# Mixture-of-experts feed-forward with LoRA and scan, followed by time mixing

A Trainium2 kernel in raw Bass, and a series of changes to it. Each change is traced through the code, then its result is given.

The kernel handles four groups of 512 rows, two sequences each, as four row tiles; each group passes through eight experts, a scan branch and a time-mixing stage. SP and ACT load data, ACT rounds each of 37 weight matrices into `w_hi`, and DVE or Pool subtracts that from `w_raw` to give `w_lo`, so that the PE can multiply with high and low parts. Three full sets at four bytes an element would take 227,328 bytes per partition, more than the roughly 208 KiB that the Trainium skill's "SBUF — State Buffer" page leaves usable, so `w_lo` lies over `w_raw` and each split works in place. Eight PSUM banks carry the products, and DVE accumulates expert outputs in `acc`. Only counted semaphores order the engines: `need` waits for `vector_low_ready` or `pool_low_ready`, `down_added` marks each half of an expert's sum, and `Chain` waits after each linked DVE instruction.

## The inputs

The reference program's inputs, by name, type and shape:

~~~text
L0_attn_x: float32 [8, 256, 256]
L0_attn_W: float32 [256, 256]
L0_attn_lam_logit: float32 [4]
L0_attn_eta: float32 [4]
L0_attn_gamma: float32 [256]
L0_attn_beta: float32 [256]
L0_ffn_Wg: float32 [8, 256, 256]
L0_ffn_Wu: float32 [8, 256, 256]
L0_ffn_Wd: float32 [8, 256, 256]
L0_ffn_Ga: float32 [2, 256, 64]
L0_ffn_Gb: float32 [2, 64, 256]
L0_ffn_Ua: float32 [2, 256, 64]
L0_ffn_Ub: float32 [2, 64, 256]
L0_ffn_Da: float32 [2, 256, 64]
L0_ffn_Db: float32 [2, 64, 256]
L0_ffn_Wr: float32 [256, 8]
L0_ffn_temperature: float32 [1]
L1_attn_Wr: float32 [256, 256]
L1_attn_Wk: float32 [256, 256]
L1_attn_Wv: float32 [256, 256]
L1_attn_Wo: float32 [256, 256]
L1_attn_decay: float32 [256]
L1_attn_gn_weight: float32 [256]
L1_attn_gn_bias: float32 [256]
L1_ffn_gate_w: float32 [8, 256]
L1_ffn_expert_w: float32 [8, 256, 256]
L1_ffn_expert_b: float32 [8, 256]
~~~

## The kernel

This version passes the check below. Parts that the changes do not touch are left out, as marked.

~~~python
import math
from contextlib import ExitStack
import numpy as np
import concourse.bass as bass
from concourse import mybir
from concourse.alu_op_type import AluOpType as ALU
F32 = mybir.dt.float32
F32R = mybir.dt.float32r
I32 = mybir.dt.int32
U32 = mybir.dt.uint32
ACT = mybir.ActivationFunctionType
AX = mybir.AxisListType
P = 128
BATCH, TIME, D = 8, 256, 256
E = 8
RANK = 64
LORA = 6
KC = D // P
GB = 2
GT = GB * TIME
TILES = GT // P
GROUPS = BATCH // GB
SCAN_STEP = 5
SCANS = 4
PAIRS = E // 2
JOBS = PAIRS * TILES
BIAS_ROWS = (0, 32, 64)
BIAS_K = 96
LN_EPS = 1e-5
GN_EPS = 1e-5
CENTER = 1.0 / math.e
LOWER = 0.5 - math.log(4.0 / 3.0)
LOWER_LOGIT = math.log(LOWER / (1.0 - LOWER))
ORDER = (2, 3, 4, 5, 6, 7, 0, 1)
NAMES = [f"gate{ORDER[0]}", f"up{ORDER[0]}"]
for _s in range(1, E):
    NAMES += [f"gate{ORDER[_s]}", f"up{ORDER[_s]}", f"down{ORDER[_s - 1]}"]
    if _s == SCAN_STEP:
        NAMES += ["mix"]
NAMES += [f"down{ORDER[E - 1]}", "r", "k", "v"] + [f"expert{_e}" for _e in range(E)] + ["o"]
WHERE = {name: n for n, name in enumerate(NAMES)}
MATS = len(NAMES)
WHOLE = slice(0, TILES)
HALVES = (slice(0, TILES // 2), slice(TILES // 2, TILES))
LORA_NAMES = ("gate0", "up0", "gate1", "up1", "down0", "down1")
CHUNKS = ((0, 1), (1, 2), (2, 4), (4, 5), (5, 8), (8, 10), (10, 13), (13, 17), (17, 21), (21, 25), (25, 28),
          (28, 32), (32, 36), (36, 37))
CHUNK_OF = {n: c for c, (first, end) in enumerate(CHUNKS) for n in range(first, end)}
assert sorted(CHUNK_OF) == list(range(MATS))
HIGH_BY = (7, 10, 14, 19, 23, 30, 34, MATS)
VECTOR_LOW = (0, 1, 28, 29, 32, 33)
POOL_LOW = tuple(n for n in range(MATS) if n not in VECTOR_LOW)
WARMUPS = 20
SMALL = 2 * KC * E + 2 * SCANS + 1 + 3 * KC
class Chain:
    def __init__(self, eng, sem):
        self.eng, self.sem, self.count = eng, sem, 0
    def __call__(self, instruction):
        self.count += 1
        instruction.then_inc(self.sem, 1)
        self.eng.wait_ge(self.sem, self.count)
def build(nc, x, weights, lora_gu, lora_down, small, bias, gamma_row, beta_row, out):
    ctx = ExitStack()
    with ctx:
        def sb(name, shape, dt=F32):
            return ctx.enter_context(nc.sbuf_tensor(name, shape, dt))
        def sem(name):
            return ctx.enter_context(nc.semaphore(name))
# ... lines 69 to 121 left out
        mv1 = sb("mv1", [P, TILES, 2])
        rstd1 = sb("rstd1", [P, TILES])
        stats_g = sb("stats_g", [P, GB, KC * 6])
        mv_g = sb("mv_g", [P, GB, 2])
        mean_g = sb("mean_g", [P, GB])
        spread_g = sb("spread_g", [P, GB])
        rstd_g = sb("rstd_g", [P, GB])
        gain_g = sb("gain_g", [P, KC, GB])
        shift_g = sb("shift_g", [P, KC, GB])
        newton = sb("newton", [P, 3, TILES])
        logit0 = sb("logit0", [P, TILES, E])
        th0 = sb("th0", [P, TILES, E])
        dist = sb("dist", [P, TILES, E])
        zone = sb("zone", [P, TILES, E])
        th_e = sb("th_e", [P, 2, TILES, E])
        den_e = sb("den_e", [P, 2, TILES, E])
        halves = den_e[:, :, :, :].rearrange("p a (u v) e -> p (a u) v e", v=2)
        top_v = sb("top_v", [P, TILES, 8])
        top_i = sb("top_i", [P, TILES, 8], U32)
# ... lines 141 to 151 left out
        G0, U0, G1, U1, D0, D1, M0, M1 = [
            ctx.enter_context(nc.psum_tensor(n, [P, 512], F32))
            for n in ("G0", "U0", "G1", "U1", "D0", "D1", "M0", "M1")]
        GU = [G0, U0, G1, U1]
        DN = [D0, D1]
        MT = [M0, M1]
        LORA_PS = [M0, M1, M0, M1, M0, M1]
        LORA_FACTORS = [(gu_factors, 0), (gu_factors, 0), (gu_factors, RANK), (gu_factors, RANK),
# ... lines 160 to 237 left out
        def at(g, per, n):
            return g * per + n
        def w_at(tile, name, k, cols=slice(0, D)):
            return tile[:, WHERE[name], k, cols]
        def load_x(eng, g, half):
            rows = x[bass.ds(g * GT + half * 2 * P, 2 * P), :]
            eng.dma_start(xres[:, 2 * half:2 * half + 2, :], rows.rearrange("(t p) d -> p t d", p=P))\
                .then_inc(x_loaded[half], 16)
        def halves_of(bank):
            return bank[:, :].rearrange("p (n d) -> p n d", n=2)
        block = ctx.enter_context(nc.Block())
        @block.sync
        def _(sp):
            def load_chunk(c):
                first, end = CHUNKS[c]
                sp.dma_start(w_raw[:, first:end, :], weights[:, first:end, :]).then_inc(chunk_loaded[c], 16)
            def load_gu(e):
                rows = slice(e * RANK, (e + 1) * RANK)
                sp.dma_start(gu_factors[rows, :, :], lora_gu[rows, :, :]).then_inc(lora_gu_loaded[e], 16)
            sp.sem_inc(stored, 16 * TILES)
            sp.sem_inc(result_ready, TILES)
            load_x(sp, 0, 0)
            for c in range(5):
                load_chunk(c)
            load_gu(0)
            for c in range(5, 7):
                load_chunk(c)
            load_gu(1)
            sp.dma_start(down_factors[:, :, :], lora_down[:, :, :]).then_inc(lora_down_loaded, 16)
            sp.wait_ge(bias_made, 1)
            for row in BIAS_ROWS:
                sp.dma_start(bias_raw[row:row + E, :], bias[:, :]).then_inc(bias_loaded, 16)
            for c in range(7, len(CHUNKS)):
                load_chunk(c)
            sp.wait_ge(toep_made, 1)
            sp.dma_start(gamma[:, :], gamma_row[:, :].partition_broadcast(P)).then_inc(gamma_loaded, 16)
            def group(g):
                for t in range(TILES):
                    sp.wait_ge(result_ready, at(g, TILES, t + 1) + TILES)
                    sp.dma_start(out[bass.ds(g * GT + t * P, P), :], ln[:, t, :]).then_inc(stored, 16)
            for g in range(GROUPS):
                group(g)
            sp.wait_ge(stored, 16 * TILES * (GROUPS + 1))
        @block.gpsimd
        def _(pool):
            nc.gpsimd.memset(ident[:, :], 0.0).then_inc(const_made, 1)
            nc.gpsimd.iota(expert_id[:, :], pattern=[[1, E]], base=0, channel_multiplier=0,
                           allow_small_or_imprecise_dtypes=True).then_inc(const_made, 1)
            nc.gpsimd.memset(carry_gain[:, 0, :], 0.0).then_inc(const_made, 1)
            nc.gpsimd.memset(bias_raw[:, :], 0.0).then_inc(bias_made, 1)
            pool.wait_ge(const_made, 3)
            nc.gpsimd.affine_select(out=ident[:, :], in_=ident[:, :], compare_op=ALU.not_equal, fill=1.0,
                                    base=0, pattern=[[-1, P]], channel_multiplier=1).then_inc(const_made, 1)
            nc.gpsimd.affine_select(out=carry_gain[:, 0, :], in_=carry_gain[:, 0, :],
                                    compare_op=ALU.not_equal, fill=1.0, base=0, pattern=[[-1, TIME]],
                                    channel_multiplier=1).then_inc(const_made, 1)
            def add_beta(g):
                pool.wait_ge(xn_ready, at(g, 2, 2))
                pool.wait_ge(xn_act_ready, at(g, 2, 2))
                for t in range(TILES):
                    last = nc.gpsimd.tensor_tensor(xres[:, t, :], xres[:, t, :], beta[:, :], ALU.add)
                last.then_inc(beta_added, 1)
            def split_low(first, end):
                for n in range(first, end):
                    pool.wait_ge(high_ready, n + 1)
                    flat = w_lo[:, n, :, :].rearrange("p k d -> p (k d)")
                    nc.gpsimd.tensor_tensor(flat, w_raw[:, n, :],
                                            w_hi[:, n, :, :].rearrange("p k d -> p (k d)").bitcast(F32),
                                            ALU.subtract).then_inc(pool_low_ready, 1)
            pool.wait_ge(beta_loaded, 16)
            add_beta(0)
            split_low(2, 4)
            pool.wait_ge(toep_made, 1)
            split_low(4, 7)
            pool.wait_ge(mid_ready, at(0, 2 * E, 2 * 1 + 2))
            split_low(7, 8)
            pool.wait_ge(routed, 1)
            split_low(8, 14)
            pool.wait_ge(mid_ready, at(0, 2 * E, 2 * 4 + 1))
            split_low(14, 17)
            pool.wait_ge(xn_ready, at(1, 2, 2))
            split_low(17, 28)
            pool.wait_ge(bias_loaded, 16 * 3)
            nc.gpsimd.tensor_copy(bias_w[:, :], bias_raw[0:BIAS_K, :]).then_inc(bias_made, 1)
            pool.wait_ge(bias_made, 2)
            row = BIAS_ROWS[1]
            nc.gpsimd.tensor_tensor(bias_w[row:row + E, :], bias_raw[row:row + E, :],
                                    bias_w[row:row + E, :].bitcast(F32), ALU.subtract).then_inc(bias_made, 1)
            pool.wait_ge(bias_made, 3)
            nc.gpsimd.memset(mean_w, 1.0 / P).then_inc(bias_made, 1)
            def scan_add(g):
                pool.wait_ge(gamma_loaded, 16)
                for t in range(TILES):
                    pool.wait_ge(scan_normed, at(g, TILES, t + 1))
                    nc.gpsimd.tensor_tensor(scan_part[:, t, :], scan_part[:, t, :], gamma[:, :], ALU.mult)\
                        .then_inc(scan_scaled, 1)
                pool.wait_ge(down_added, at(g, 2 * E, 2 * SCAN_STEP + 2))
                for t in range(TILES):
                    pool.wait_ge(scan_scaled, at(g, TILES, t + 1))
                    nc.gpsimd.tensor_tensor(acc[:, t, :], acc[:, t, :], scan_part[:, t, :], ALU.add)\
                        .then_inc(scan_added, 1)
            def att_low(g):
                for c in range(KC):
                    pool.wait_ge(att_hi_ready, at(g, KC, c + 1))
                    nc.gpsimd.tensor_tensor(att_lo[:, c, :], ln[:, 2 * c:2 * c + 2, :].rearrange("p b t -> p (b t)"),
                                            att_hi[:, c, :].bitcast(F32), ALU.subtract).then_inc(att_lo_ready, 1)
            for g in range(GROUPS):
                if 0 < g < GROUPS - 1:
                    add_beta(g + 1)
                scan_add(g)
                if g == 0:
                    pool.wait_ge(yn_ready, TILES)
                    split_low(30, 32)
                    pool.wait_ge(gain_ready, 1)
                    split_low(34, 36)
                    add_beta(1)
                    split_low(36, MATS)
                att_low(g)
        @block.tensor
        def _(pe):
            def need(name):
                n = WHERE[name]
                if n in VECTOR_LOW:
                    pe.wait_ge(vector_low_ready, VECTOR_LOW.index(n) + 1)
                else:
                    pe.wait_ge(pool_low_ready, POOL_LOW.index(n) + 1)
            def passes(out_ap, pairs, first=True, last=True):
                n = 0
                for a_hi, a_lo, b_hi, b_lo in pairs:
# ... lines 367 to 370 left out
                return ins
            def lora(i):
                src, row = LORA_FACTORS[i]
                a, b = src[row:row + RANK, 2 * (i % 2), :], src[row:row + RANK, 2 * (i % 2) + 1, :]
                for k in range(KC):
                    ins = nc.tensor.matmul(LORA_PS[i][:, k * D:(k + 1) * D], a[:, k * P:(k + 1) * P], b,
                                           start=True, stop=True)
                ins.then_inc(lora_ps, 1)
            def transpose_x(g):
                for k in range(KC):
                    for t in range(TILES):
                        if k == 0:
                            if t < 2:
                                pe.wait_ge(xn_ready, at(g, 2, t + 1))
                            else:
                                pe.wait_ge(xn_act_ready, at(g, 2, t - 1))
                        ins = nc.tensor.transpose(MT[k][:, t * P:(t + 1) * P], ln[:, t, k * P:(k + 1) * P],
                                                  ident[:, :])
                    ins.then_inc(xT_ps, 1)
            def router(bank, layer, hi, lo, done):
                for t in range(TILES):
                    cols = slice(t * P, (t + 1) * P)
                    for n, (part, k) in enumerate([(part, k) for part in (hi, lo) for k in range(KC)]):
                        ins = nc.tensor.matmul(bank[:, t * 2 * E:(t + 1) * 2 * E], part[:, k, cols],
                                               routers[:, layer, k, :, :].rearrange("p a e -> p (a e)"),
                                               start=n == 0, stop=n == 2 * KC - 1)
                ins.then_inc(done, 1)
            def scan_input(g):
                need("mix")
                for b in range(GB):
                    for half in range(2):
                        cols = slice((2 * b + half) * P, (2 * b + half + 1) * P)
                        ins = passes(MT[b][:, half * D:(half + 1) * D],
                                     [(xT_hi[:, k, cols], xT_lo[:, k, cols], w_at(w_hi, "mix", k),
                                       w_at(w_lo, "mix", k)) for k in range(KC)])
                    ins.then_inc(z_ps, 1)
            def scan(g):
                pe.wait_ge(z_lo_ready, at(g, GB, GB))
                now = (toep_hi[:, 0:P], toep_lo[:, 0:P])
                before = (toep_hi[:, P:TIME], toep_lo[:, P:TIME])
                passes(M0[:, :], [(*now, yT_hi[:, 0, :], yT_lo[:, 0, :])]).then_inc(h_ps, 1)
                passes(M1[:, :], [(*before, yT_hi[:, 0, :], yT_lo[:, 0, :]),
                                  (*now, yT_hi[:, 1, :], yT_lo[:, 1, :])]).then_inc(h_ps, 1)
# ... lines 414 to 429 left out
            def gate_up(g, e, chunks=range(KC)):
                for q in [2 * c + up for c in chunks for up in range(2)]:
                    c, up = q // 2, q % 2
                    if e:
                        pe.wait_ge(mid_ready if up else silu_ready, at(g, 2 * E, 2 * (e - 1) + c + 1))
                    name = f"{'up' if up else 'gate'}{ORDER[e]}"
                    if c == 0:
                        need(name)
                    passes(GU[q][:, :], [(w_at(w_hi, name, k, slice(c * P, (c + 1) * P)),
                                          w_at(w_lo, name, k, slice(c * P, (c + 1) * P)),
                                          xT_hi[:, k, :], xT_lo[:, k, :]) for k in range(KC)])\
                        .then_inc(gu_ps, 1)
# ... lines 442 to 461 left out
            def logits(g, parts=1):
                pe.wait_ge(yT_lo_ready, at(g, KC, KC * parts))
                router(M1, 1, yT_hi, yT_lo, logit1_ps)
# ... lines 465 to 491 left out
            def moments(g, step):
                pe.wait_ge(bias_made, 4)
                pe.wait_ge(moments_ready, at(g, 2, step + 1))
                src = mv_g[:, :, 0] if step == 0 else spread_g[:, :]
                nc.tensor.matmul(D1[:, 4 * step:4 * step + GB], mean_w, src, start=True, stop=True)\
                    .then_inc(moments_ps, 1)
            def transpose_gates(g):
                pe.wait_ge(gates_ready, at(g, 1, 1))
                for t in range(TILES):
                    ins = nc.tensor.transpose(D0[0:BIAS_K, t * P:(t + 1) * P], gates_wide[:, t, :], ident[:, :])
                ins.then_inc(gatesT_ps, 1)
# ... lines 503 to 515 left out
            pe.wait_ge(warm_made, 1)
            for _ in range(WARMUPS):
                nc.tensor.matmul(D1[:, :], xT_lo[:, 0, 0:P], xT_lo[:, 0, :], start=True, stop=True)
            pe.wait_ge(const_made, 5)
            transpose_x(0)
            first_gate_up()
            gate_up(0, 0, [1])
            pe.wait_ge(routers_ready, 1)
            router(M0, 0, xT_hi, xT_lo, logit0_ps)
            def group(g, nxt):
                for e in range(1, E):
                    gate_up(g, e)
                    if e == SCAN_STEP + 1:
                        scan(g)
                    if g == 0 and e == 2:
                        pe.wait_ge(logit0_ready, 1)
                        pe.wait_ge(lora_gu_loaded[0], 16)
                        for i in (0, 1):
                            lora(i)
                    if g == 0 and e == 3:
                        pe.wait_ge(lora_added, 2)
                        pe.wait_ge(lora_gu_loaded[1], 16)
                        for i in (2, 3):
                            lora(i)
                    if g == 0 and e == 4:
                        pe.wait_ge(lora_added, 4)
                        pe.wait_ge(lora_down_loaded, 16)
                        for i in (4, 5):
                            lora(i)
                    if e == 1:
                        pe.wait_ge(logit0_ready, at(g, 1, 1))
                        pe.wait_ge(result_ready, at(g, TILES, 0) + TILES)
                    down(g, e - 1)
                    if e == SCAN_STEP:
                        pe.wait_ge(lora_added, LORA)
                        scan_input(g)
                    if e == E - 1 and nxt is not None:
# ... lines 553 to 555 left out
                pe.wait_ge(silu_ready, at(g, 2 * E, 2 * E))
                pe.wait_ge(mid_ready, at(g, 2 * E, 2 * E))
                if nxt is not None:
                    pe.wait_ge(xT_lo_ready, at(nxt, KC, KC))
                    gate_up(nxt, 0, [0])
                    pe.wait_ge(down_added, at(g, 2 * E, 2 * E - 1))
                    router(D0, 0, xT_hi, xT_lo, logit0_ps)
                    transpose_y(g)
                    gate_up(nxt, 0, [1])
                    logits(g)
                    pe.wait_ge(silu_ready, at(nxt, 2 * E, 2))
                    pe.wait_ge(mid_ready, at(nxt, 2 * E, 2))
                    pe.wait_ge(logit0_ready, at(nxt, 1, 1))
                    pe.wait_ge(down_added, at(g, 2 * E, 2 * E))
                    for c in range(KC):
                        project_rkv(g, c)
                else:
                    pe.wait_ge(scan_normed, at(g, TILES, TILES))
                    transpose_y(g, HALVES[0])
                    pe.wait_ge(yT_lo_ready, at(g, KC, KC))
                    pe.wait_ge(down_added, at(g, 2 * E, 2 * E))
                    project_rkv(g, 0, HALVES[0])
                    transpose_y(g, HALVES[1])
# ... lines 579 to 593 left out
                pe.wait_ge(y_added, at(g, JOBS, JOBS))
            for g in range(GROUPS):
                group(g, g + 1 if g < GROUPS - 1 else None)
        @block.scalar
        def _(act):
            def copy(o, i):
                return nc.scalar.activation(o, i, ACT.Copy)
            act.dma_start(small_in[:, :], small[:, :]).then_inc(small_loaded, 16)
            load_x(act, 0, 1)
            act.dma_start(beta[:, :], beta_row[:, :].partition_broadcast(P)).then_inc(beta_loaded, 16)
            def high(n):
                if NAMES[n] in LORA_NAMES:
                    act.wait_ge(lora_added, LORA_NAMES.index(NAMES[n]) + 1)
                else:
                    act.wait_ge(chunk_loaded[CHUNK_OF[n]], 16)
                copy(w_hi[:, n, :, :].rearrange("p k d -> p (k d)"), w_raw[:, n, :]).then_inc(high_ready, 1)
            def x_high(g):
                for k in range(KC):
                    act.wait_ge(xT_ps, at(g, KC, k + 1))
                    copy(xT_hi[:, k, :], MT[k][:, :]).then_inc(xT_hi_ready, 1)
            def z_high(g):
                for b in range(GB):
                    act.wait_ge(z_ps, at(g, GB, b + 1))
                    copy(z_hi[:, :, b, :], halves_of(MT[b])).then_inc(z_hi_ready, 1)
            def silu(g, e, c, mid_used=True):
                act.wait_ge(gu_ps, at(g, 4 * E, 4 * e + 2 * c + 1))
                if mid_used:
                    act.wait_ge(mid_lo_ready, at(g, 2 * E, 2 * (e - 1) + c + 1 if e else 0))
                nc.scalar.activation(mid[:, c, :], GU[2 * c][:, :], ACT.Silu).then_inc(silu_ready, 1)
            def mid_high(g, e, c):
                act.wait_ge(mid_ready, at(g, 2 * E, 2 * e + c + 1))
                copy(mid_hi[:, e % 2, c, :], mid[:, c, :]).then_inc(mid_hi_ready, 1)
            def route_start(g):
                act.wait_ge(logit0_ready, at(g, 1, 1))
                nc.scalar.activation(th0[:, :, :], logit0[:, :, :], ACT.Tanh, scale=0.5).then_inc(route_act, 1)
            def route_exp(g):
                act.wait_ge(route_dve, at(g, 1, 1))
                nc.scalar.activation(th_e[:, 0, :, :], dist[:, :, :], ACT.Tanh, scale=-1.0 / (2 * 0.1))\
                    .then_inc(route_act, 1)
                nc.scalar.activation(th_e[:, 1, :, :], dist[:, :, :], ACT.Tanh, scale=-1.0 / (2 * 0.3))\
                    .then_inc(route_act, 1)
            def scan_norm(g):
                act.wait_ge(scan_stats_ready, at(g, 1, 1))
                for t in range(TILES):
                    nc.scalar.activation(scan_part[:, t, :], MT[t % 2][:, (t // 2) * D:(t // 2 + 1) * D],
                                         ACT.Identity, scale=rstd_h[:, t:t + 1], bias=shift_h[:, t:t + 1])\
                        .then_inc(scan_normed, 1)
            def x_norm(g):
                act.wait_ge(x_shift_ready, at(g, 1, 1))
                for t in (2, 3):
                    nc.scalar.activation(ln[:, t, :], xres[:, t, :], ACT.Identity, scale=rstd0[:, t:t + 1],
                                         bias=shift0[:, t:t + 1]).then_inc(xn_act_ready, 1)
            act.wait_ge(small_loaded, 16)
            nc.scalar.activation(shift0[:, 0:1], temp, ACT.Silu).then_inc(table_loaded, 1)
            nc.scalar.activation(lam[:, 0, :], lam[:, 0, :], ACT.Tanh, scale=0.5).then_inc(lam_tanh, 1)
            nc.scalar.activation(decay, decay, ACT.Tanh, scale=0.5).then_inc(decay_tanh, 1)
            high(0)
            high(1)
            x_norm(0)
            high(2)
            x_high(0)
            high(3)
            silu(0, 0, 0, mid_used=False)
            high(4)
            silu(0, 0, 1, mid_used=False)
            for c in range(KC):
                mid_high(0, 0, c)
            high(5)
            high(6)
            route_start(0)
            silu(0, 1, 0)
            route_exp(0)
            silu(0, 1, 1)
            for c in range(KC):
                mid_high(0, 1, c)
            for n in range(7, 10):
                high(n)
            def group(g, nxt, split_weights=False):
                for e in range(2 if split_weights else 1, E):
# ... lines 673 to 685 left out
                    if e == 2 and nxt is not None:
                        act.wait_ge(down_added, at(g, 2 * E, 2))
                        for half in range(2):
                            load_x(act, nxt, half)
# ... lines 690 to 692 left out
                for part, tiles in enumerate([WHOLE] if nxt is not None else HALVES):
                    cols = slice(tiles.start * P, tiles.stop * P)
                    for k in range(KC):
                        act.wait_ge(yT_ps, at(g, KC, KC * part + k + 1))
                        copy(yT_hi[:, k, cols], MT[k][:, cols]).then_inc(yT_hi_ready, 1)
                if nxt is not None:
# ... lines 699 to 702 left out
                def tanh_r(c, mid_used, parts=1):
                    act.wait_ge(rkv_ps, at(g, 6, 3 * c + 1 + 6 * (parts - 1)))
                    act.wait_ge(mid_lo_ready, mid_used)
                    nc.scalar.activation(mid[:, c, :], GU[2 * c][:, :], ACT.Tanh, scale=0.5)\
                        .then_inc(r_ready, 1)
                def tanh_gap():
                    act.wait_ge(gap_ready, at(g, 1, 1))
                    nc.scalar.activation(th1[:, :], gap[:, :], ACT.Tanh, scale=0.5).then_inc(th1_ready, 1)
# ... lines 711 to 715 left out
                else:
                    for c in range(KC):
                        tanh_r(c, at(g, 2 * E, 2 * E), parts=2)
                    tanh_gap()
                act.wait_ge(gatesT_ps, at(g, 1, 1))
                copy(gatesT[:, :], D0[0:BIAS_K, :]).then_inc(gatesT_ready, 1)
                act.wait_ge(gain_ready, at(g, 1, 1))
                for c in range(KC):
                    for b in range(GB):
# ... lines 725 to 727 left out
                for c in range(KC):
                    act.wait_ge(normed, at(g, 4, GB * (c + 1)))
                    copy(att_hi[:, c, :], ln[:, 2 * c:2 * c + 2, :].rearrange("p b t -> p (b t)"))\
                        .then_inc(att_hi_ready, 1)
# ... lines 732 to 734 left out
        def _(dve):
            v = nc.vector
            setup = Chain(dve, chain_setup)
            front = Chain(dve, chain_front)
            scan = Chain(dve, chain_scan)
            back = Chain(dve, chain_back)
            def carry_wait():
                v.memset(carrier[:, :], 0.0)
            def rsqrt(link, y, var, eps, n):
                w, t, q = [newton[:, i, 0:n] for i in range(3)]
                link(v.tensor_scalar(w, var, eps, None, ALU.add))
                link(v.tensor_scalar(y.bitcast(I32), w.bitcast(I32), -0.5, float(0x5F3759DF), ALU.mult, ALU.add))
                link(v.tensor_tensor(t, y, w, ALU.mult))
                link(v.tensor_tensor(t, t, y, ALU.mult))
                link(v.scalar_tensor_tensor(q, t, -10.0 / 3.0, t, ALU.add, ALU.mult))
                link(v.scalar_tensor_tensor(y, q, 5.0, y, ALU.add, ALU.mult))
                link(v.tensor_tensor(t, y, w, ALU.mult))
                link(v.scalar_tensor_tensor(q, t, -0.5 * 0.375 ** 3, y, ALU.mult, ALU.mult))
                link(v.scalar_tensor_tensor(y, q, 1.5 * 0.375, y, ALU.add, ALU.mult))
            def norm_stats(link, tiles, stats, mv, rstd):
                for t in range(TILES):
                    ins = v.bn_stats(stats[:, t, :], tiles[t])
                norm_end(link, ins, stats, mv, rstd)
            def norm_end(link, last_stats, stats, mv, rstd, tiles=WHOLE):
                link(last_stats)
                carry_wait()
                for t in range(tiles.start, tiles.stop):
                    ins = v.bn_aggr(mv[:, t, :], stats[:, t, :])
                link(ins)
                rsqrt(link, rstd[:, tiles], mv[:, tiles, 1], LN_EPS, tiles.stop - tiles.start)
            def low(o, i, hi):
                return v.tensor_tensor(o, i, hi.bitcast(F32), ALU.subtract)
            def x_stats(g):
                for t in range(TILES):
                    if t % 2 == 0:
                        dve.wait_ge(x_loaded[t // 2], at(g, 16, 16))
                    ins = v.bn_stats(stats0[:, t, :], xres[:, t, :])
                return ins
            def x_norm(g, last_stats):
                norm_end(front, last_stats, stats0, mv0, rstd0)
                if g == 0:
                    dve.wait_ge(table_loaded, 1)
                v.scalar_tensor_tensor(shift0[:, :], mv0[:, :, 0], -1.0, rstd0[:, :], ALU.mult, ALU.mult)\
                    .then_inc(x_shift_ready, 1)
                for t in range(2):
                    v.tensor_scalar(ln[:, t, :], xres[:, t, :], mv0[:, t, 0:1], rstd0[:, t:t + 1],
                                    ALU.subtract, ALU.mult).then_inc(xn_ready, 1)
            def x_low(g):
                for k in range(KC):
                    dve.wait_ge(xT_hi_ready, at(g, KC, k + 1))
                    low(xT_lo[:, k, :], MT[k][:, :], xT_hi[:, k, :]).then_inc(xT_lo_ready, 1)
            def z_low(g):
                for b in range(GB):
                    dve.wait_ge(z_hi_ready, at(g, GB, b + 1))
                    low(z_lo[:, :, b, :], halves_of(MT[b]), z_hi[:, :, b, :]).then_inc(z_lo_ready, 1)
            def scan_stats(g):
                dve.wait_ge(h_ps, at(g, 2, 2))
                norm_stats(scan, [MT[t % 2][:, (t // 2) * D:(t // 2 + 1) * D] for t in range(TILES)],
                           stats_h, mv_h, rstd_h)
                v.scalar_tensor_tensor(shift_h[:, :], mv_h[:, :, 0], -1.0, rstd_h[:, :], ALU.mult, ALU.mult)\
                    .then_inc(scan_stats_ready, 1)
# ... lines 796 to 808 left out
            def per_tile(a):
                return a.unsqueeze(2).broadcast_to([P, TILES, E])
            def route_start(g, bank=D0):
                dve.wait_ge(logit0_ps, at(g, 1, 1))
                front(v.tensor_scalar(halves[:, :, :, :].rearrange("p t a e -> p (t a e)"),
                                      bank[:, 0:TILES * 2 * E], inv_temp[:, 0:1], None, ALU.mult))
                v.tensor_tensor(logit0[:, :, :], halves[:, :, 0, :], halves[:, :, 1, :], ALU.add)\
                    .then_inc(logit0_ready, 1)
                dve.wait_ge(logit0_ready, at(g, 1, 1))
                front(v.tensor_scalar(zone[:, :, :], logit0[:, :, :], LOWER_LOGIT, None, ALU.is_ge))
                front(v.scalar_tensor_tensor(zone[:, :, :], logit0[:, :, :], 0.0, zone[:, :, :],
                                             ALU.is_le, ALU.mult))
            def route_middle(g):
                dve.wait_ge(route_act, at(g, 3, 1))
                front(v.tensor_scalar(dist[:, :, :], th0[:, :, :], 0.5, 0.5 - CENTER, ALU.mult, ALU.add))
                v.scalar_tensor_tensor(dist[:, :, :], dist[:, :, :], -1.0, dist[:, :, :], ALU.mult, ALU.max)\
                    .then_inc(route_dve, 1)
# ... lines 826 to 838 left out
            def route_end(g):
                front(v.tensor_tensor(zone[:, :, :], picked[:, :, 0, :], picked[:, :, 1, :], ALU.add))
                front(v.tensor_tensor(fall, fall, zone[:, :, :], ALU.mult))
                def norm(row):
                    front(v.tensor_reduce(sums[:, :], row, AX.X, ALU.add))
                    front(v.tensor_scalar(sums[:, :], sums[:, :], 1e-8, None, ALU.max))
                    front(v.reciprocal(sums[:, :], sums[:, :]))
# ... lines 846 to 856 left out
                else:
                    front(ins)
            def mid_mul(g, e, chunks=range(KC)):
                for c in chunks:
                    dve.wait_ge(silu_ready, at(g, 2 * E, 2 * e + c + 1))
                    dve.wait_ge(gu_ps, at(g, 4 * E, 4 * e + 2 * c + 2))
                    v.tensor_tensor(mid[:, c, :], mid[:, c, :], GU[2 * c + 1][:, :], ALU.mult)\
                        .then_inc(mid_ready, 1)
            def mid_low(g, e, chunks=range(KC)):
                for c in chunks:
                    dve.wait_ge(mid_hi_ready, at(g, 2 * E, 2 * e + c + 1))
                    low(mid_lo[:, e % 2, c, :], mid[:, c, :], mid_hi[:, e % 2, c, :]).then_inc(mid_lo_ready, 1)
            def down_add(g, e, halves=range(2)):
                if e == 0:
                    dve.wait_ge(beta_added, at(g, 1, 1))
                for t in [2 * h + i for h in halves for i in range(2)]:
                    if t % 2 == 0:
                        dve.wait_ge(down_ps, at(g, 2 * E, 2 * e + t // 2 + 1))
                    ins = v.scalar_tensor_tensor(acc[:, t, :], DN[t // 2][:, (t % 2) * D:(t % 2 + 1) * D],
                                                 weight0[:, t, ORDER[e]:ORDER[e] + 1],
                                                 (acc if e else xres)[:, t, :],
                                                 ALU.mult, ALU.add)
                    if t % 2:
                        ins.then_inc(down_added, 1)
            def y_add(g, h):
                down_add(g, E - 1, [h])
                dve.wait_ge(down_added, at(g, 2 * E, 2 * (E - 1) + h + 1))
                for t in (2 * h, 2 * h + 1):
                    ins = v.bn_stats(stats1[:, t, :], acc[:, t, :])
                return ins
            def y_norm(g, last_stats, tiles=WHOLE):
                norm_end(back, last_stats, stats1, mv1, rstd1, tiles)
                for t in range(tiles.start, tiles.stop):
                    v.tensor_scalar(ln[:, t, :], acc[:, t, :], mv1[:, t, 0:1], rstd1[:, t:t + 1],
                                    ALU.subtract, ALU.mult).then_inc(yn_ready, 1)
            def y_low(g, part=0, tiles=WHOLE):
                cols = slice(tiles.start * P, tiles.stop * P)
                for k in range(KC):
                    dve.wait_ge(yT_hi_ready, at(g, KC, KC * part + k + 1))
                    low(yT_lo[:, k, cols], MT[k][:, cols], yT_hi[:, k, cols]).then_inc(yT_lo_ready, 1)
# ... lines 897 to 938 left out
            def moments_start(g):
                carry_wait()
                v.bn_aggr(mv_g[:, 0, :], stats_g[:, 0, :])
                v.bn_aggr(mv_g[:, 1, :], stats_g[:, 1, :]).then_inc(moments_ready, 1)
                dve.wait_ge(moments_ready, at(g, 2, 1))
# ... lines 944 to 969 left out
            def result(g):
                dve.wait_ge(y_added, at(g, JOBS, JOBS))
                for t in range(TILES):
                    if t % 2 == 0:
                        dve.wait_ge(proj_ps, at(g, 2, t // 2 + 1))
                    v.tensor_tensor(ln[:, t, :], acc[:, t, :], DN[t // 2][:, (t % 2) * D:(t % 2 + 1) * D],
                                    ALU.add).then_inc(result_ready, 1)
            def make_scan_matrix(scans):
                if 0 in scans:
                    dve.wait_ge(lam_tanh, 1)
                    dve.wait_ge(const_made, 5)
                    setup(v.tensor_scalar(lam[:, 0, :], lam[:, 0, :], 0.5, 0.5, ALU.mult, ALU.add))
                unit, run = carry_gain[:, 0, :], carry_gain[:, 1, :]
                for k in scans:
                    setup(v.tensor_tensor_scan(run, lam[:, 0, k:k + 1].broadcast_to([P, TIME]), unit, 0.0,
                                               ALU.mult, ALU.add))
                    setup(v.scalar_tensor_tensor(gamma[:, :], run, lam[:, 1, k:k + 1],
                                                 gamma[:, :] if k else unit, ALU.mult, ALU.add))
                if SCANS - 1 in scans:
                    setup(v.tensor_copy(toep_hi[:, :], gamma[:, :]))
                    low(toep_lo[:, :], gamma[:, :], toep_hi[:, :]).then_inc(toep_made, 1)
            def make_carry_gain(c):
                if c == 0:
                    dve.wait_ge(toep_made, 1)
                    dve.wait_ge(decay_tanh, 1)
                    setup(v.tensor_scalar(decay, decay, 0.5, 0.5, ALU.mult, ALU.add))
                    setup(v.tensor_scalar(decay, decay, 1e-7, None, ALU.max))
                p = carry_gain[:, c, :]
                d = decay[:, c:c + 1].broadcast_to([P, TIME - 1])
                setup(v.memset(p[:, 0:1], 1.0))
                setup(v.tensor_tensor_scan(p[:, 1:TIME], d, d, 1.0, ALU.mult, ALU.min))
                setup(v.tensor_scalar(p, p, 1e10, 1.0, ALU.mult, ALU.min))
            def split_routers():
                dve.wait_ge(small_loaded, 16)
                setup(v.reciprocal(inv_temp[:, :], temp))
                hi, lo = [routers[:, :, :, part, :].rearrange("p n k e -> p (n k) e") for part in range(2)]
                setup(v.tensor_copy(hi, router_raw))
                low(lo, router_raw, hi).then_inc(routers_ready, 1)
            def add_lora(i):
                n = WHERE[LORA_NAMES[i]]
                dve.wait_ge(chunk_loaded[CHUNK_OF[n]], 16)
                dve.wait_ge(lora_ps, i + 1)
                v.tensor_tensor(w_raw[:, n, :], w_raw[:, n, :], LORA_PS[i][:, :], ALU.add).then_inc(lora_added, 1)
            def vector_low(n):
                dve.wait_ge(high_ready, n + 1)
                low(w_lo[:, n, :, :].rearrange("p k d -> p (k d)"), w_raw[:, n, :],
                    w_hi[:, n, :, :].rearrange("p k d -> p (k d)")).then_inc(vector_low_ready, 1)
            v.memset(xT_lo[:, 0, :].bitcast(F32), 0.0).then_inc(warm_made, 1)
            split_routers()
            x_norm(0, x_stats(0))
            vector_low(0)
            x_low(0)
            vector_low(1)
            make_scan_matrix(range(SCANS))
            mid_mul(0, 0)
            mid_low(0, 0)
            route_start(0, M0)
            mid_mul(0, 1, [0])
            route_middle(0)
            route_best(0)
            mid_mul(0, 1, [1])
            def group(g, nxt, first=False):
                for e in range(1, E):
                    if not (first and e == 1):
                        mid_mul(g, e, [0])
                        if first and e in (3, 4, 5):
                            add_lora(2 * e - 6)
                            add_lora(2 * e - 5)
                        if first and e in (6, 7):
                            vector_low(VECTOR_LOW[2 * e - 10])
                            vector_low(VECTOR_LOW[2 * e - 9])
                        if e == SCAN_STEP - 1 and nxt is not None:
                            dve.wait_ge(stored, at(g, 16 * TILES, 16 * TILES))
                            stats = x_stats(nxt)
                        mid_mul(g, e, [1])
                    mid_low(g, e)
                    if e == 1:
                        route_end(g)
                    if e == SCAN_STEP + 1:
                        scan_stats(g)
                    if e == E - 1:
                        dve.wait_ge(scan_added, at(g, TILES, TILES))
                    down_add(g, e - 1)
                    if e == SCAN_STEP - 1 and nxt is not None:
                        x_norm(nxt, stats)
                    if e == SCAN_STEP:
                        z_low(g)
                    if first and e in (3, 5):
                        make_carry_gain((e - 3) // 2)
                if nxt is not None:
                    x_low(nxt)
                if nxt is None:
                    stats = y_add(g, 0)
                    dve.wait_ge(stored, at(g, 16 * TILES, 16 * TILES))
                    y_norm(g, stats, HALVES[0])
                    stats = y_add(g, 1)
                    y_low(g, 0, HALVES[0])
                    y_norm(g, stats, HALVES[1])
# ... lines 1068 to 1101 left out
def kernel(L0_attn_x, L0_attn_W, L0_attn_lam_logit, L0_attn_eta, L0_attn_gamma, L0_attn_beta, L0_ffn_Wg,
# ... lines 1103 to 1115 left out
    def factors(pairs):
        return np.stack([m for first, second in pairs for m in (a(first).T, a(second))], axis=1)
# ... lines 1118 to 1139 left out
    args = [nc.dram_tensor(k, v.shape, mybir.dt.from_np(v.dtype), kind="ExternalInput").ap()
            for k, v in arrays.items()]
    out = nc.dram_tensor("out", (BATCH * TIME, D), F32, kind="ExternalOutput").ap()
# ... lines 1143 to 1146 left out
~~~

## The check

Each version is built for the chip and then run in the instruction-level simulator with its race detector on. The run must end, and the outputs must be finite and agree with the reference within bounds. A version can fail by a data race (a PSUM bank conflict among them), a semaphore race, a deadlock, NaN or inf, wrong values, a read of memory that it has not written, or a refusal by the build. The simulator fills memory that was never written with NaN and refuses most reads of bytes that still belong to an earlier tile.

## Change 1, to the kernel above

~~~diff
--- before.py
+++ after.py
@@ -37,7 +37,7 @@
     NAMES += [f"gate{ORDER[_s]}", f"up{ORDER[_s]}", f"down{ORDER[_s - 1]}"]
     if _s == SCAN_STEP:
         NAMES += ["mix"]
-NAMES += [f"down{ORDER[E - 1]}", "r", "k", "v"] + [f"expert{_e}" for _e in range(E)] + ["o"]
+NAMES = NAMES[:-1] + ["r", "k", "v"] + NAMES[-1:] + [f"down{ORDER[E - 1]}"] + [f"expert{_e}" for _e in range(E)] + ["o"]
 WHERE = {name: n for n, name in enumerate(NAMES)}
 MATS = len(NAMES)
 WHOLE = slice(0, TILES)
@@ -47,9 +47,10 @@
           (28, 32), (32, 36), (36, 37))
 CHUNK_OF = {n: c for c, (first, end) in enumerate(CHUNKS) for n in range(first, end)}
 assert sorted(CHUNK_OF) == list(range(MATS))
-HIGH_BY = (7, 10, 14, 19, 23, 30, 34, MATS)
-VECTOR_LOW = (0, 1, 28, 29, 32, 33)
+HIGH_BY = (7, 10, 16, 21, 26, 32, 35, MATS)
+VECTOR_LOW = (0, 1)
 POOL_LOW = tuple(n for n in range(MATS) if n not in VECTOR_LOW)
+FIRST_BETA = 3
 WARMUPS = 20
 SMALL = 2 * KC * E + 2 * SCANS + 1 + 3 * KC
 class Chain:
@@ -257,11 +258,11 @@
             sp.sem_inc(stored, 16 * TILES)
             sp.sem_inc(result_ready, TILES)
             load_x(sp, 0, 0)
-            for c in range(5):
+            for c in range(6):
                 load_chunk(c)
+            sp.dma_start(beta[:, :], beta_row[:, :].partition_broadcast(P)).then_inc(beta_loaded, 16)
             load_gu(0)
-            for c in range(5, 7):
-                load_chunk(c)
+            load_chunk(6)
             load_gu(1)
             sp.dma_start(down_factors[:, :, :], lora_down[:, :, :]).then_inc(lora_down_loaded, 16)
             sp.wait_ge(bias_made, 1)
@@ -304,8 +305,7 @@
                     nc.gpsimd.tensor_tensor(flat, w_raw[:, n, :],
                                             w_hi[:, n, :, :].rearrange("p k d -> p (k d)").bitcast(F32),
                                             ALU.subtract).then_inc(pool_low_ready, 1)
-            pool.wait_ge(beta_loaded, 16)
-            add_beta(0)
+            pool.wait_ge(xn_act_ready, 2)
             split_low(2, 4)
             pool.wait_ge(toep_made, 1)
             split_low(4, 7)
@@ -313,10 +313,14 @@
             split_low(7, 8)
             pool.wait_ge(routed, 1)
             split_low(8, 14)
-            pool.wait_ge(mid_ready, at(0, 2 * E, 2 * 4 + 1))
-            split_low(14, 17)
+            pool.wait_ge(beta_loaded, 16)
+            pool.wait_ge(down_added, at(0, 2 * E, 2 * FIRST_BETA))
+            for t in range(TILES):
+                ins = nc.gpsimd.tensor_tensor(acc[:, t, :], acc[:, t, :], beta[:, :], ALU.add)
+            ins.then_inc(beta_added, 1)
+            split_low(14, 20)
             pool.wait_ge(xn_ready, at(1, 2, 2))
-            split_low(17, 28)
+            split_low(20, 32)
             pool.wait_ge(bias_loaded, 16 * 3)
             nc.gpsimd.tensor_copy(bias_w[:, :], bias_raw[0:BIAS_K, :]).then_inc(bias_made, 1)
             pool.wait_ge(bias_made, 2)
@@ -347,7 +351,7 @@
                 scan_add(g)
                 if g == 0:
                     pool.wait_ge(yn_ready, TILES)
-                    split_low(30, 32)
+                    split_low(32, 34)
                     pool.wait_ge(gain_ready, 1)
                     split_low(34, 36)
                     add_beta(1)
@@ -600,7 +604,6 @@
                 return nc.scalar.activation(o, i, ACT.Copy)
             act.dma_start(small_in[:, :], small[:, :]).then_inc(small_loaded, 16)
             load_x(act, 0, 1)
-            act.dma_start(beta[:, :], beta_row[:, :].partition_broadcast(P)).then_inc(beta_loaded, 16)
             def high(n):
                 if NAMES[n] in LORA_NAMES:
                     act.wait_ge(lora_added, LORA_NAMES.index(NAMES[n]) + 1)
@@ -655,11 +658,11 @@
             high(3)
             silu(0, 0, 0, mid_used=False)
             high(4)
+            high(5)
             silu(0, 0, 1, mid_used=False)
+            high(6)
             for c in range(KC):
                 mid_high(0, 0, c)
-            high(5)
-            high(6)
             route_start(0)
             silu(0, 1, 0)
             route_exp(0)
@@ -867,7 +870,7 @@
                     dve.wait_ge(mid_hi_ready, at(g, 2 * E, 2 * e + c + 1))
                     low(mid_lo[:, e % 2, c, :], mid[:, c, :], mid_hi[:, e % 2, c, :]).then_inc(mid_lo_ready, 1)
             def down_add(g, e, halves=range(2)):
-                if e == 0:
+                if e == (0 if g else FIRST_BETA):
                     dve.wait_ge(beta_added, at(g, 1, 1))
                 for t in [2 * h + i for h in halves for i in range(2)]:
                     if t % 2 == 0:
@@ -1035,9 +1038,6 @@
                         if first and e in (3, 4, 5):
                             add_lora(2 * e - 6)
                             add_lora(2 * e - 5)
-                        if first and e in (6, 7):
-                            vector_low(VECTOR_LOW[2 * e - 10])
-                            vector_low(VECTOR_LOW[2 * e - 9])
                         if e == SCAN_STEP - 1 and nxt is not None:
                             dve.wait_ge(stored, at(g, 16 * TILES, 16 * TILES))
                             stats = x_stats(nxt)
@@ -1054,8 +1054,8 @@
                         x_norm(nxt, stats)
                     if e == SCAN_STEP:
                         z_low(g)
-                    if first and e in (3, 5):
-                        make_carry_gain((e - 3) // 2)
+                    if first and e in (2, 5):
+                        make_carry_gain(e // 3)
                 if nxt is not None:
                     x_low(nxt)
                 if nxt is None:
~~~

The change reorders `NAMES`, gives Pool most vector splits, moves the `beta` load to SP, adds group 0's beta to `acc`, and reschedules some ACT and DVE work. Two things are to be checked: whether Pool's `acc` update is ordered against every `down_add` without a circular wait, and whether Pool splits every `POOL_LOW` matrix once, in order, before the PE needs it.

`down_added` rises twice per expert, so Pool's wait for `at(0, 2 * E, 2 * FIRST_BETA)` is a wait for 6, the end of `down_add(0, 2)`. The next DVE write of `acc` is `down_add(0, 3)`, where `e == (0 if g else FIRST_BETA)` waits for `beta_added` at 1, raised by Pool's last add. Reaching 6 takes no Pool split above matrix 10, and Pool has split 2 to 13 before it waits. SP loads `beta` with no wait ahead of it, and ACT's load is gone. In later groups `add_beta(g)` raises the g + 1 that `down_add(g, 0)` awaits. The update is ordered on both sides and closes no circle.

`POOL_LOW` is now 2 to 36, so `need` waits for n - 1. Pool splits 2–3, 4–6, 7, 8–13, 14–19, 20–31, then 32–33, 34–35 and 36: 35 splits, each once, in index order. `down0` is now 26, inside `split_low(20, 32)`, which waits for `xn_ready` at 4 from DVE's `e` = 4. `high(26)` needs `lora_added` at 5, raised at `e` = 5, whose matrices 14 and 15 are already split. The printed ACT lines take `range(7, 10)`, from `HIGH_BY[0]` to `HIGH_BY[1]`, after step 1's `silu` and `mid_high`; by that pattern 26 belongs to step 5, behind the `silu` that DVE awaits there. Each count stands for its matrix.

Verdict: it passes the check.

Result: the version passed the check.

## Change 2, to the kernel above

~~~diff
--- before.py
+++ after.py
@@ -342,9 +342,9 @@
                     nc.gpsimd.tensor_tensor(att_lo[:, c, :], ln[:, 2 * c:2 * c + 2, :].rearrange("p b t -> p (b t)"),
                                             att_hi[:, c, :].bitcast(F32), ALU.subtract).then_inc(att_lo_ready, 1)
             for g in range(GROUPS):
+                scan_add(g)
                 if 0 < g < GROUPS - 1:
                     add_beta(g + 1)
-                scan_add(g)
                 if g == 0:
                     pool.wait_ge(yn_ready, TILES)
                     split_low(30, 32)
@@ -387,14 +387,15 @@
                         ins = nc.tensor.transpose(MT[k][:, t * P:(t + 1) * P], ln[:, t, k * P:(k + 1) * P],
                                                   ident[:, :])
                     ins.then_inc(xT_ps, 1)
-            def router(bank, layer, hi, lo, done):
-                for t in range(TILES):
+            def router(bank, layer, hi, lo, done, tiles=WHOLE):
+                for t in range(tiles.start, tiles.stop):
                     cols = slice(t * P, (t + 1) * P)
                     for n, (part, k) in enumerate([(part, k) for part in (hi, lo) for k in range(KC)]):
                         ins = nc.tensor.matmul(bank[:, t * 2 * E:(t + 1) * 2 * E], part[:, k, cols],
                                                routers[:, layer, k, :, :].rearrange("p a e -> p (a e)"),
                                                start=n == 0, stop=n == 2 * KC - 1)
-                ins.then_inc(done, 1)
+                if tiles.stop == TILES:
+                    ins.then_inc(done, 1)
             def scan_input(g):
                 need("mix")
                 for b in range(GB):
~~~

The change puts `scan_add(g)` ahead of `add_beta(g + 1)` on Pool and gives `router` a `tiles` argument that defaults to `WHOLE`. Two things are to be checked: whether `beta_added` and `scan_added` each reach the counts that DVE awaits without a circular wait, and whether every `router` call covers the tiles its reader uses and raises `done` exactly once.

In iteration g, `scan_add(g)` waits for `scan_normed` up to 4g + 4, from ACT's step 7 of group g, and `down_added` at 16g + 12, from DVE's step 6. That group's `down_add(g, 0)` needs `beta_added` at g + 1, which Pool raised in an earlier iteration or before the loop. `add_beta(g + 1)` waits for `xn_ready` at 2g + 4, given by `x_norm(nxt, stats)` at DVE's step 4. The count it raises, g + 2, is first awaited by `down_add(g + 1, 0)`, in the next group. DVE's wait for `scan_added` at 4g + 4 falls in step 7. So `scan_add(g)` needs nothing that `add_beta(g + 1)` produces, and both counts arrive. For g = 0 the guard `0 < g` is false and the order is unchanged.

`WHOLE` is `slice(0, TILES)`, so `range(tiles.start, tiles.stop)` gives tiles 0 to 3. The old signature took five arguments, so every call gets the default. Four tiles fill 64 columns, the `TILES * 2 * E` that `route_start` reads. `tiles.stop == TILES` is 4 == 4, so the last matmul raises `done` once per call.

Verdict: it passes the check.

Result: the version passed the check.

## Change 3, on top of change 1

~~~diff
--- before.py
+++ after.py
@@ -351,7 +351,7 @@
                 scan_add(g)
                 if g == 0:
                     pool.wait_ge(yn_ready, TILES)
-                    split_low(32, 34)
+                    split_low(30, 32)
                     pool.wait_ge(gain_ready, 1)
                     split_low(34, 36)
                     add_beta(1)
@@ -1023,8 +1023,10 @@
             vector_low(0)
             x_low(0)
             vector_low(1)
-            make_scan_matrix(range(SCANS))
-            mid_mul(0, 0)
+            make_scan_matrix((0, 1))
+            mid_mul(0, 0, [0])
+            make_scan_matrix((2, 3))
+            mid_mul(0, 0, [1])
             mid_low(0, 0)
             route_start(0, M0)
             mid_mul(0, 1, [0])
~~~

The change makes Pool's `split_low` after the `yn_ready` wait cover matrices 30 and 31 instead of 32 and 33, and interleaves `make_scan_matrix` with `mid_mul(0, 0)`. Two things are to be checked: whether the two-part scan setup builds the same `gamma` and raises `toep_made` without a circular wait, and whether every `w_lo` slot is written before the PE reads it.

`make_scan_matrix((0, 1))` contains 0, so it takes both waits and rescales `lam`, then builds `gamma` from `unit` at k = 0 and adds k = 1. `make_scan_matrix((2, 3))` continues on `gamma`, since `gamma[:, :] if k else unit` picks it, and contains 3, so it raises `toep_made`. Between them `mid_mul(0, 0, [0])` writes only `mid` and waits for `silu_ready` at 1 and `gu_ps` at 2, products of matrices 0 and 1 that `vector_low` has already split. This place holds.

Pool's `split_low(20, 32)` has already covered 30 and 31. Three sets of 75,776 bytes do not fit the usable part of a partition, so `w_lo[:, n]` lies over `w_raw[:, n, :]`, and that call replaced the raw values. After `yn_ready` reaches 4, `split_low(30, 32)` reads `w_raw[:, 30, :]` again, from bytes that now belong to `w_lo`. The read is refused; a chip would subtract the high part twice.

Matrices 32 and 33 lose their Pool split, yet `POOL_LOW` gives them counts 31 and 32, which the repeated splits raise. The PE would meet that later, since count 31 comes from the refused instruction.

Verdict: it reads memory that it has not written, or goes out of bounds.

Result: the version read memory that it had not written, or went out of bounds.

~~~text
RuntimeError: Attempt to read data for sbuf tensor w_raw_49 (id: 8) accessed memory that's potentially conflicting with
  - w_lo (line 67, 
~~~
